# A change to a kernel

A Trainium2 kernel in raw Bass. Each change is traced through the code before it is run; then its result is given, and at the end why.

## The kernel

This version passes the check below.

~~~python
import concourse.bass as bass
from concourse import mybir
from contextlib import ExitStack
FP32 = mybir.dt.float32
FP32R = mybir.dt.float32r
INT32 = mybir.dt.int32
ALU = mybir.AluOpType
ACT = mybir.ActivationFunctionType
P = 128
B = 512
D = 128
F = 27
FP = 32
NCTX = 16
NPAIR = F * (F - 1) // 2
H1, H2 = 512, 256
J1, J2 = H1 // P, H2 // P
NL = F - 1
CH = B // P
NS = 4
NQ = P // NS
GB = 2
GRAM_M = 32 * (NS - 1) + F - 1
GF = 4
N_PICK = 9
PICK_LOW = 5
SPLIT = 15
TABLE_ROWS = 1250
RING = 10
ACT_HOT = 2
KT = 3
LOW = range(1, SPLIT)
HIGH = range(SPLIT, F)
LOW_STEPS = (len(LOW) + 3) // 4
HIGH_ROWS = [SPLIT + KT * g + KT - 1 for g in range(4)]
def high_place(n):
    return divmod(n - SPLIT, KT)
def low_place(n):
    return (n - 1) % 4, (n - 1) // 4
def pack_free_rows():
    free = [[32 - HIGH_ROWS[g], 32 * g + HIGH_ROWS[g], t] for g in range(4) for t in range(KT)]
    slots = {}
    for n in reversed(LOW):
        room = min((f for f in free if f[0] >= n), key=lambda f: f[0])
        slots[n] = (room[1], room[2])
        room[0] -= n
        room[1] += n
    ctx, row = [], 0
    for room in sorted(free, key=lambda f: -f[0]):
        k = min(room[0], NCTX - row)
        if k > 0:
            ctx.append((row, k, room[1], room[2]))
            row += k
    return slots, ctx
LOW_AT, CTX_AT = pack_free_rows()
def plan_features(rows):
    order = sorted(range(F), key=lambda f: (rows[f], f))
    picked, gathered = sorted(order[:N_PICK]), sorted(order[N_PICK:])
    n_low = SPLIT - PICK_LOW
    return picked[:PICK_LOW] + gathered[:n_low] + gathered[n_low:] + picked[PICK_LOW:]
PICK_POS = list(range(PICK_LOW)) + list(range(F - N_PICK + PICK_LOW, F))
GATHER_POS = range(PICK_LOW, F - N_PICK + PICK_LOW)
LOW_GROUPS = [range(a, min(a + GF, SPLIT)) for a in range(PICK_LOW, SPLIT, GF)]
GROUPS = LOW_GROUPS + [range(a, min(a + GF, GATHER_POS[-1] + 1)) for a in range(SPLIT, GATHER_POS[-1] + 1, GF)]
QSTEP = 8
QB = QSTEP // GB
GRAMS = [(c, q0) for c in range(CH) for q0 in range(0, NQ, QSTEP)]
GRAMS_OF_CHUNK = NQ // QSTEP
def turns(chunk, first=0, end=len(GROUPS)):
    return [("turn", chunk, k) for k in range(first, end)]
def grams(chunk, first=0, end=GRAMS_OF_CHUNK):
    return [("gram", chunk * GRAMS_OF_CHUNK + i) for i in range(first, end)]
STEPS = [("pick", i) for i in range(6)] + turns(0) + [("pick", i) for i in range(6, N_PICK)]
STEPS += grams(0) + turns(1) + grams(1) + [("layer1", 0)] + [("layer2", 0), ("layer3", 0)] + turns(2)
STEPS += grams(2) + turns(3, 0, 3) + [("layer1", 1), ("layer2", 1), ("layer3", 1)]
STEPS += turns(3, 3) + grams(3, 0, 2) + [("layer1", 2)] + grams(3, 2) + [("layer2", 2), ("layer3", 2)]
STEPS += [("layer1", 3), ("layer2", 3), ("layer3", 3)]
FILLS = [s for s in STEPS if s[0] in ("pick", "turn")]
def fill_evicted(fill):
    kind = FILLS[fill][0]
    return kind, sum(1 for s in FILLS[:fill + 1] if s[0] == kind)
def turns_evicted(chunk, k):
    return 1 + [s for s in FILLS if s[0] == "turn"].index(("turn", chunk, k))
def build(nc, ids, ids_t, tables, feature, ctx_t, w1, w1_low, b1, w2, b2, w3, out):
    with ExitStack() as stack:
        def sbuf(name, shape, dt=FP32):
            return stack.enter_context(nc.sbuf_tensor(name, shape, dt))
        def psum(name, shape):
            return stack.enter_context(nc.psum_tensor(name, shape, FP32))
        def sem(name):
            return stack.enter_context(nc.semaphore(name))
        picked = [tables[feature[pos]] for pos in PICK_POS]
        blocks = [-(-t.shape[0] // P) for t in picked]
        parts = [t.shape[0] // b for t, b in zip(picked, blocks)]
        assert all(p * b == t.shape[0] for p, b, t in zip(parts, blocks, picked))
        first_block = [sum(blocks[:i]) for i in range(N_PICK + 1)]
        max_blocks = max(blocks)
        spread = P - 16
        idx = sbuf("idx", [P, CH, F], INT32)
        ids_all = sbuf("ids_all", [P, N_PICK, B], INT32)
        row_of = {b: sbuf(f"row_of_{b}", [P, b]) for b in sorted(set(blocks))}
        minus_row = {b: sbuf(f"minus_row_{b}", [P, b]) for b in sorted(set(blocks))}
        table = sbuf("table", [P, 2, max_blocks, D])
        table_hi = sbuf("table_hi", [P, 2, max_blocks, D], FP32R)
        table_lo = sbuf("table_lo", [P, 2, max_blocks, D], FP32R)
        hot = sbuf("hot", [P, RING, B], FP32R)
        distance = sbuf("distance", [P, B])
        ident = sbuf("ident", [P, P])
        rows = sbuf("rows", [P, CH, len(GATHER_POS), D])
        emb = sbuf("emb", [P, CH, NQ, NS, FP])
        z = sbuf("z", [P, KT, B])
        z_low = sbuf("z_low", [P, LOW_STEPS, B])
        w1s = sbuf("w1s", [P, KT, H1])
        w2s = sbuf("w2s", [P, J1, H2])
        w3s = sbuf("w3s", [P, J2])
        b1s = sbuf("b1s", [P, J1])
        b2s = sbuf("b2s", [P, J2])
        h1 = sbuf("h1", [P, 2, J1, P])
        h2 = sbuf("h2", [P, 2, J2, P])
        y = sbuf("y", [1, B])
        turn_bank = [psum(f"turn_bank_{i}", [P, GF, P]) for i in range(2)]
        gram = psum("gram", [P, 2 * GB, 512])
        hidden = [psum(f"hidden_{i}", [P, 4, P]) for i in range(2)]
        low_w1 = table[:, :, :, :].rearrange("p a b d -> p (a b d)")[:, 0:LOW_STEPS * H1]
        ids_in = sem("ids_in")
        first_ids_in = sem("first_ids_in")
        other_ids_in = sem("other_ids_in")
        table_in = [sem(f"table_in_{i}") for i in range(2)]
        gathered = [[sem(f"gathered_{c}_{k}") for k in range(len(GROUPS))] for c in range(CH)]
        rows_numbered = sem("rows_numbered")
        rows_negated = sem("rows_negated")
        ident_zeroed = sem("ident_zeroed")
        ident_made = sem("ident_made")
        emb_zeroed = sem("emb_zeroed")
        z_zeroed = sem("z_zeroed")
        hi_written = sem("hi_written")
        lo_written = sem("lo_written")
        hot_dve = sem("hot_dve")
        hot_act = sem("hot_act")
        distance_written = sem("distance_written")
        hot_used = sem("hot_used")
        weights_in = sem("weights_in")
        turned = sem("turned")
        emb_act = sem("emb_act")
        emb_dve = sem("emb_dve")
        gram_done = sem("gram_done")
        z_dve = sem("z_dve")
        z_act = sem("z_act")
        low_moved = [sem(f"low_moved_{c}") for c in range(CH - 1)]
        low_w1_in = sem("low_w1_in")
        l1_done = sem("l1_done")
        h1_written = sem("h1_written")
        l2_done = sem("l2_done")
        h2_written = sem("h2_written")
        l3_done = sem("l3_done")
        y_written = sem("y_written")
        out_stored = sem("out_stored")
        n_weight_dmas = 5 + len(CTX_AT)
        block = stack.enter_context(nc.Block())
        def act_blocks(i):
            return range(blocks[i] - ACT_HOT, blocks[i])
        def hot_slot(i, k):
            return (first_block[i] + k) % RING
        def gram_quadrants(i):
            return range(0, 3) if i % 2 else range(0, 2)
        def evict_gram(copy, i, quadrants):
            c, q0 = GRAMS[i]
            bank = (i % 2) * GB
            for s in quadrants:
                src = gram[32 * s:32 * s + 32, bank:bank + GB, 0:QB * NS * NL].rearrange(
                    "p k (q s n) -> p k q s n", q=QB, s=NS)[:, :, :, s, :]
                col = c * P + s * NQ + q0
                for g in range(4):
                    steps = len(range(1 + g, SPLIT, 4))
                    dst = z_low[32 * g:32 * g + SPLIT - 1, 0:steps, col:col + QSTEP]
                    copy(dst.rearrange("p t (k q) -> p k q t", k=GB), src[0:SPLIT - 1, :, :, g:g + 4 * steps - 3:4])
                    first = SPLIT + KT * g - 1
                    dst = z[32 * g:32 * g + HIGH_ROWS[g], :, col:col + QSTEP]
                    last = copy(dst.rearrange("p t (k q) -> p k q t", k=GB),
                                src[0:HIGH_ROWS[g], :, :, first:first + KT])
            return last
        @block.sync
        def _(sp):
            def load_table(i):
                if i >= 2:
                    sp.wait_ge(lo_written, i - 1)
                view = picked[i].rearrange("(p b) d -> p b d", b=blocks[i])
                for a, e in ((0, spread), (spread, parts[i])):
                    sp.dma_start(table[a:e, i % 2, 0:blocks[i], :], view[a:e, :, :]).then_inc(table_in[i % 2], 16)
            sp.dma_start(idx[:, :, :], ids.rearrange("(c p) f -> p c f", p=P)).then_inc(ids_in, 16)
            sp.dma_start(ids_all[:, 0, :], ids_t[0:1, 0:B].to_broadcast([P, B])).then_inc(first_ids_in, 16)
            load_table(0)
            sp.dma_start(ids_all[:, 1:N_PICK, :].rearrange("p i b -> p (i b)"),
                         ids_t[0:1, B:N_PICK * B].to_broadcast([P, (N_PICK - 1) * B])).then_inc(other_ids_in, 16)
            for i in range(1, N_PICK):
                load_table(i)
            sp.dma_start(w1s[:, :, :], w1).then_inc(weights_in, 16)
            sp.dma_start(w2s[:, :, :], w2.rearrange("(t p) n -> p t n", p=P)).then_inc(weights_in, 16)
            sp.dma_start(w3s[:, :], w3).then_inc(weights_in, 16)
            sp.dma_start(b1s[:, :], b1).then_inc(weights_in, 16)
            sp.dma_start(b2s[:, :], b2).then_inc(weights_in, 16)
            sp.wait_ge(z_zeroed, 2)
            for row, k, part, t in CTX_AT:
                sp.dma_start(z[part:part + k, t, :], ctx_t[row:row + k, :]).then_inc(weights_in, 16)
            sp.wait_ge(lo_written, N_PICK)
            sp.dma_start(low_w1, w1_low).then_inc(low_w1_in, 16)
            for c in range(CH - 1):
                sp.wait_ge(z_dve, GRAMS_OF_CHUNK * (c + 1))
                sp.wait_ge(z_act, GRAMS_OF_CHUNK * (c + 1))
                cols = slice(c * P, (c + 1) * P)
                for n in LOW:
                    g, t = low_place(n)
                    part, kt = LOW_AT[n]
                    sp.dma_start(z[part:part + n, kt, cols], z_low[32 * g:32 * g + n, t, cols]).then_inc(
                        low_moved[c], 16)
            sp.wait_ge(y_written, CH)
            sp.dma_start(out, y[:, :]).then_inc(out_stored, 16)
            sp.wait_ge(out_stored, 16)
        @block.gpsimd
        def _(pool):
            for b in row_of:
                nc.gpsimd.iota(row_of[b][:, :], pattern=[[1, b]], base=0, channel_multiplier=b,
                               allow_small_or_imprecise_dtypes=True).then_inc(rows_numbered, 1)
            nc.gpsimd.memset(ident[:, :], 0.0).then_inc(ident_zeroed, 1)
            pool.wait_ge(ident_zeroed, 1)
            nc.gpsimd.affine_select(out=ident[:, :], in_=ident[:, :], compare_op=ALU.not_equal, fill=1.0,
                                    base=0, pattern=[[-1, P]], channel_multiplier=1).then_inc(ident_made, 1)
            pool.wait_ge(ids_in, 16)
            for c in range(CH):
                for k, group in enumerate(GROUPS):
                    for pos in group:
                        f = feature[pos]
                        pool.indirect_dma_start(
                            out=rows[:, c, pos - PICK_LOW, :], out_offset=None, in_=tables[f][:, :],
                            in_offset=bass.IndirectOffsetOnAxis(ap=idx[:, c, f:f + 1], axis=0),
                        ).then_inc(gathered[c][k], 16)
        @block.vector
        def _(dve):
            def make_hot(i):
                dve.wait_ge(other_ids_in if i else first_ids_in, 16)
                n = parts[i]
                for k in range(blocks[i]):
                    if k in act_blocks(i):
                        continue
                    if first_block[i] + k >= RING:
                        dve.wait_ge(hot_used, first_block[i] + k - RING + 1)
                    nc.vector.tensor_scalar(hot[0:n, hot_slot(i, k), :], ids_all[0:n, i, :],
                                            row_of[blocks[i]][0:n, k:k + 1], None, ALU.is_equal).then_inc(hot_dve, 1)
            def split_low(i):
                n = parts[i]
                dve.wait_ge(hi_written, i + 1)
                if i >= 2:
                    dve.wait_ge(hot_used, first_block[i - 1])
                nc.vector.tensor_tensor(table_lo[0:n, i % 2, 0:blocks[i], :], table[0:n, i % 2, 0:blocks[i], :],
                                        table_hi[0:n, i % 2, 0:blocks[i], :].bitcast(FP32),
                                        ALU.subtract).then_inc(lo_written, 1)
            dve.wait_ge(rows_numbered, len(row_of))
            for b in row_of:
                nc.vector.tensor_scalar(minus_row[b][:, :], row_of[b][:, :], -1.0, None,
                                        ALU.mult).then_inc(rows_negated, 1)
            make_hot(0)
            split_low(0)
            split_low(1)
            for step in STEPS:
                if step[0] == "pick":
                    i = step[1]
                    if i + 1 < N_PICK:
                        make_hot(i + 1)
                    if i + 2 < N_PICK:
                        split_low(i + 2)
                    if i == N_PICK - 4:
                        nc.vector.memset(z[:, :, :], 0.0).then_inc(z_zeroed, 1)
                        nc.vector.memset(z_low[:, :, (CH - 1) * P:B], 0.0).then_inc(z_zeroed, 1)
                    if i == N_PICK - 2:
                        nc.vector.memset(emb[:, :, :, :, F:FP].rearrange("p c q s f -> p (c q s) f"),
                                         0.0).then_inc(emb_zeroed, 1)
                elif step[0] == "turn":
                    _, c, k = step
                    group = GROUPS[k]
                    fill = FILLS.index(step)
                    dve.wait_ge(turned, turns_evicted(c, k))
                    nc.vector.tensor_copy(
                        emb[:, c, :, :, group[0]:group[-1] + 1],
                        turn_bank[fill % 2][:, 0:len(group), :].rearrange("p f (s q) -> p q s f", s=NS),
                    ).then_inc(emb_dve, 1)
                elif step[0] == "gram":
                    if step[1] == 0:
                        dve.wait_ge(z_zeroed, 2)
                    dve.wait_ge(gram_done, step[1] + 1)
                    evict_gram(nc.vector.tensor_copy, step[1], gram_quadrants(step[1])).then_inc(z_dve, 1)
        @block.scalar
        def _(act):
            def split_high(i):
                n = parts[i]
                act.wait_ge(table_in[i % 2], 32 * (i // 2 + 1))
                if i >= 2:
                    act.wait_ge(hot_used, first_block[i - 1])
                nc.scalar.copy(table_hi[0:n, i % 2, 0:blocks[i], :], table[0:n, i % 2, 0:blocks[i], :]).then_inc(
                    hi_written, 1)
            def make_hot(i):
                n = parts[i]
                act.wait_ge(other_ids_in if i else first_ids_in, 16)
                for k in act_blocks(i):
                    made = ACT_HOT * i + k - act_blocks(i)[0]
                    if first_block[i] + k >= RING:
                        act.wait_ge(hot_used, first_block[i] + k - RING + 1)
                    if made >= 1:
                        act.wait_ge(hot_act, made)
                    nc.scalar.activation(distance[0:n, :], ids_all[0:n, i, :], ACT.Abs,
                                         bias=minus_row[blocks[i]][0:n, k:k + 1]).then_inc(distance_written, 1)
                    act.wait_ge(distance_written, made + 1)
                    nc.scalar.activation(hot[0:n, hot_slot(i, k), :], distance[0:n, :], ACT.Relu,
                                         bias=1.0, scale=-1.0).then_inc(hot_act, 1)
            act.wait_ge(rows_negated, len(row_of))
            split_high(0)
            make_hot(0)
            split_high(1)
            for step in STEPS:
                if step[0] == "pick":
                    i = step[1]
                    fill = FILLS.index(step)
                    if i + 1 < N_PICK:
                        make_hot(i + 1)
                    act.wait_ge(hot_used, first_block[i + 1])
                    nc.scalar.copy(
                        emb[:, :, :, :, PICK_POS[i]],
                        turn_bank[fill % 2][:, :, :].rearrange("p c (s q) -> p c q s", s=NS)).then_inc(emb_act, 1)
                    if i + 2 < N_PICK:
                        split_high(i + 2)
                elif step[0] == "gram":
                    if step[1] == 0:
                        act.wait_ge(z_zeroed, 2)
                    act.wait_ge(gram_done, step[1] + 1)
                    evict_gram(nc.scalar.copy, step[1], range(gram_quadrants(step[1])[-1] + 1, NS)).then_inc(z_act, 1)
                elif step[0] == "layer1":
                    c = step[1]
                    if c == 0:
                        act.wait_ge(weights_in, 16 * n_weight_dmas)
                    for j in range(J1):
                        if j % 2 == 0:
                            act.wait_ge(l1_done, 2 * c + j // 2 + 1)
                        last = nc.scalar.activation(h1[:, c % 2, j, :], hidden[j // 2][:, j % 2, :], ACT.Relu,
                                                    bias=b1s[:, j:j + 1])
                    last.then_inc(h1_written, 1)
                elif step[0] == "layer2":
                    c = step[1]
                    for j in range(J2):
                        act.wait_ge(l2_done, 2 * c + j + 1)
                        last = nc.scalar.activation(h2[:, c % 2, j, :], hidden[j][:, 2, :], ACT.Relu,
                                                    bias=b2s[:, j:j + 1])
                    last.then_inc(h2_written, 1)
                elif step[0] == "layer3":
                    c = step[1]
                    act.wait_ge(l3_done, c + 1)
                    nc.scalar.copy(y[:, c * P:(c + 1) * P], hidden[0][0:1, 3, :]).then_inc(y_written, 1)
        @block.tensor
        def _(pe):
            def wait_bank(fill):
                if fill >= 2:
                    kind, count = fill_evicted(fill - 2)
                    if kind == "pick":
                        pe.wait_ge(emb_act, count)
                    else:
                        pe.wait_ge(emb_dve, count)
            pe.wait_ge(ident_made, 1)
            for step in STEPS:
                if step[0] == "pick":
                    i = step[1]
                    fill = FILLS.index(step)
                    wait_bank(fill)
                    pe.wait_ge(lo_written, i + 1)
                    n = parts[i]
                    bank = turn_bank[fill % 2][:, :, :].rearrange("p c s -> p (c s)")
                    dve_blocks = blocks[i] - ACT_HOT
                    for k in range(blocks[i]):
                        if k in act_blocks(i):
                            pe.wait_ge(hot_act, ACT_HOT * i + k - dve_blocks + 1)
                        else:
                            pe.wait_ge(hot_dve, first_block[i] - ACT_HOT * i + k + 1)
                        nc.tensor.matmul(bank, table_hi[0:n, i % 2, k, :], hot[0:n, hot_slot(i, k), :],
                                         start=(k == 0), stop=False)
                        last = nc.tensor.matmul(bank, table_lo[0:n, i % 2, k, :], hot[0:n, hot_slot(i, k), :],
                                                start=False, stop=(k == blocks[i] - 1))
                        last.then_inc(hot_used, 1)
                elif step[0] == "turn":
                    _, c, k = step
                    group = GROUPS[k]
                    fill = FILLS.index(step)
                    wait_bank(fill)
                    pe.wait_ge(gathered[c][k], 16 * len(group))
                    for pos in group:
                        last = nc.tensor.transpose(turn_bank[fill % 2][:, pos - group[0], :],
                                                   rows[:, c, pos - PICK_LOW, :], ident[:, :])
                    last.then_inc(turned, 1)
                elif step[0] == "gram":
                    i = step[1]
                    c, q0 = GRAMS[i]
                    if i == 0:
                        pe.wait_ge(emb_zeroed, 1)
                        pe.wait_ge(emb_act, N_PICK)
                    if i >= 2:
                        pe.wait_ge(z_dve, i - 1)
                        pe.wait_ge(z_act, i - 1)
                    pe.wait_ge(emb_dve, turns_evicted(c, len(GROUPS) - 1))
                    for k in range(GB):
                        for qq in range(QB):
                            q = q0 + k * QB + qq
                            last = nc.tensor.matmul(
                                gram[0:GRAM_M, (i % 2) * GB + k, qq * NS * NL:(qq + 1) * NS * NL],
                                emb[:, c, q, :, :].rearrange("p s f -> p (s f)")[:, 0:GRAM_M],
                                emb[:, c, q, :, 1:F], start=True, stop=True)
                    last.then_inc(gram_done, 1)
                elif step[0] == "layer1":
                    c = step[1]
                    cols = slice(c * P, (c + 1) * P)
                    if c == 0:
                        pe.wait_ge(weights_in, 16 * n_weight_dmas)
                    else:
                        pe.wait_ge(y_written, c)
                    pe.wait_ge(z_dve, GRAMS_OF_CHUNK * (c + 1))
                    pe.wait_ge(z_act, GRAMS_OF_CHUNK * (c + 1))
                    terms = [(w1s[:, t, :], z[:, t, cols]) for t in range(KT)]
                    if c < CH - 1:
                        pe.wait_ge(low_moved[c], 16 * len(LOW))
                    else:
                        pe.wait_ge(low_w1_in, 16)
                        terms += [(low_w1[:, t * H1:(t + 1) * H1], z_low[:, t, cols]) for t in range(LOW_STEPS)]
                    for j in range(J1):
                        for t, (w, x) in enumerate(terms):
                            last = nc.tensor.matmul(hidden[j // 2][:, j % 2, :], w[:, j * P:(j + 1) * P], x,
                                                    start=(t == 0), stop=(t == len(terms) - 1))
                        if j % 2 == 1:
                            last.then_inc(l1_done, 1)
                elif step[0] == "layer2":
                    c = step[1]
                    pe.wait_ge(h1_written, c + 1)
                    for j in range(J2):
                        for t in range(J1):
                            last = nc.tensor.matmul(hidden[j][:, 2, :], w2s[:, t, j * P:(j + 1) * P],
                                                    h1[:, c % 2, t, :], start=(t == 0), stop=(t == J1 - 1))
                        last.then_inc(l2_done, 1)
                elif step[0] == "layer3":
                    c = step[1]
                    pe.wait_ge(h2_written, c + 1)
                    for t in range(J2):
                        last = nc.tensor.matmul(hidden[0][0:1, 3, :], w3s[:, t:t + 1],
                                                h2[:, c % 2, t, :], start=(t == 0), stop=(t == J2 - 1))
                    last.then_inc(l3_done, 1)
def kernel(**inputs):
    import numpy as _np
    import concourse.bacc as _bacc
    from concourse import mybir as _mybir
    from concourse.bass_utils import run_bass_kernel_spmd as _run
    nc = _bacc.Bacc("TRN2", target_bir_lowering=False, num_devices=1)
    arrays = {}
    def dram(name, a):
        a = _np.ascontiguousarray(a)
        arrays[f"in_{name}_dram"] = a
        return nc.dram_tensor(f"in_{name}_dram", a.shape, _mybir.dt.from_np(a.dtype), kind="ExternalInput").ap()
    ids = dram("ids", inputs["ids"])
    tables = [dram(f"tbl_{f}", inputs[f"tbl_{f}"]) for f in range(F)]
    feature = plan_features([t.shape[0] for t in tables])
    ids_t = dram("ids_t", _np.asarray(inputs["ids"]).T[[feature[pos] for pos in PICK_POS]].reshape(1, N_PICK * B))
    ctx_t = dram("ctx_t", _np.asarray(inputs["dense_ctx"]).T)
    w_top1 = _np.asarray(inputs["W_top1"])
    w1_rows = _np.zeros((P, KT, H1), w_top1.dtype)
    first_pair = [f * (F - 1) - f * (f - 1) // 2 - f - 1 for f in range(F)]
    w1_low_rows = _np.zeros((P, LOW_STEPS, H1), w_top1.dtype)
    for n in range(1, F):
        part, t = LOW_AT[n] if n < SPLIT else (32 * high_place(n)[0], high_place(n)[1])
        for m in range(n):
            a, b = sorted((feature[m], feature[n]))
            w1_rows[part + m, t] = w_top1[first_pair[a] + b]
            if n < SPLIT:
                g, t_low = low_place(n)
                w1_low_rows[32 * g + m, t_low] = w_top1[first_pair[a] + b]
    w1_low = dram("W_top1_low", w1_low_rows.reshape(P, LOW_STEPS * H1))
    for row, k, part, t in CTX_AT:
        w1_rows[part:part + k, t] = w_top1[NPAIR + row:NPAIR + row + k]
    w1 = dram("W_top1", w1_rows)
    b1 = dram("b_top1", _np.asarray(inputs["b_top1"]).reshape(J1, P).T)
    w2 = dram("W_top2", inputs["W_top2"])
    b2 = dram("b_top2", _np.asarray(inputs["b_top2"]).reshape(J2, P).T)
    w3 = dram("W_top3", _np.asarray(inputs["W_top3"]).reshape(J2, P).T)
    out = nc.dram_tensor("out_0_dram", (1, B), FP32, kind="ExternalOutput").ap()
    build(nc, ids, ids_t, tables, feature, ctx_t, w1, w1_low, b1, w2, b2, w3, out)
    r = _run(nc, [arrays], core_ids=[0])
    return _np.asarray(r.results[0]["out_0_dram"]).reshape(B, 1)
~~~

## The check

Each version is built for the chip and then run in the instruction-level simulator with its race detector on. The run must end, and the outputs must be finite and agree with the reference within bounds. A version can fail by a data race, a semaphore race, a deadlock, NaN or inf, wrong values, a read of memory that it has not written, or a refusal by the build. The simulator fills memory that was never written with NaN and refuses most reads of bytes that still belong to an earlier tile.

## Change 1, to the kernel above

~~~diff
--- before.py
+++ after.py
@@ -26,7 +26,10 @@
 PICK_LOW = 5
 SPLIT = 15
 TABLE_ROWS = 1250
+IDS_PARTS = [(0, 1), (1, 3), (3, N_PICK)]
 RING = 10
+SPLITS = 3
+ROW_CHUNKS = 3
 ACT_HOT = 2
 KT = 3
 LOW = range(1, SPLIT)
@@ -64,23 +67,32 @@
 GROUPS = LOW_GROUPS + [range(a, min(a + GF, GATHER_POS[-1] + 1)) for a in range(SPLIT, GATHER_POS[-1] + 1, GF)]
 QSTEP = 8
 QB = QSTEP // GB
+MOVED = CH - 2
 GRAMS = [(c, q0) for c in range(CH) for q0 in range(0, NQ, QSTEP)]
 GRAMS_OF_CHUNK = NQ // QSTEP
 def turns(chunk, first=0, end=len(GROUPS)):
     return [("turn", chunk, k) for k in range(first, end)]
 def grams(chunk, first=0, end=GRAMS_OF_CHUNK):
     return [("gram", chunk * GRAMS_OF_CHUNK + i) for i in range(first, end)]
-STEPS = [("pick", i) for i in range(6)] + turns(0) + [("pick", i) for i in range(6, N_PICK)]
-STEPS += grams(0) + turns(1) + grams(1) + [("layer1", 0)] + [("layer2", 0), ("layer3", 0)] + turns(2)
-STEPS += grams(2) + turns(3, 0, 3) + [("layer1", 1), ("layer2", 1), ("layer3", 1)]
-STEPS += turns(3, 3) + grams(3, 0, 2) + [("layer1", 2)] + grams(3, 2) + [("layer2", 2), ("layer3", 2)]
-STEPS += [("layer1", 3), ("layer2", 3), ("layer3", 3)]
+def weave(*runs):
+    return [step for run in runs for step in run]
+def picks(first, end):
+    return [("pick", i) for i in range(first, end)]
+STEPS = weave(
+    picks(0, 4), turns(0, 0, 1), picks(4, 5), turns(0, 1, 3), picks(5, 6), turns(0, 3, 4), picks(6, 7), turns(0, 4),
+    picks(7, N_PICK),
+    grams(0, 0, 2), turns(1, 0, 1), grams(0, 2, 3), turns(1, 1, 3), grams(0, 3, 4), turns(1, 3),
+    grams(1), [("layer1", 0)], turns(2, 0, 2), [("layer2", 0)], turns(2, 2, 3), [("layer3", 0)], turns(2, 3),
+    grams(2, 0, 2), [("layer1", 1)], grams(2, 2, 3), [("layer2", 1)], grams(2, 3), [("layer3", 1)], turns(3, 0, 2),
+    [("layer1", 2)], turns(3, 2, 3), [("layer2", 2)], turns(3, 3, 4), [("layer3", 2)], turns(3, 4),
+    grams(3), [("layer1", 3), ("layer2", 3), ("layer3", 3)])
 FILLS = [s for s in STEPS if s[0] in ("pick", "turn")]
-def fill_evicted(fill):
-    kind = FILLS[fill][0]
-    return kind, sum(1 for s in FILLS[:fill + 1] if s[0] == kind)
-def turns_evicted(chunk, k):
-    return 1 + [s for s in FILLS if s[0] == "turn"].index(("turn", chunk, k))
+def on_act(step):
+    return step[0] == "pick" or step[2] % 2 == 1
+def evicted(step):
+    return sum(1 for s in FILLS[:FILLS.index(step) + 1] if on_act(s) == on_act(step))
+def turned_at(step):
+    return sum(1 for s in FILLS[:FILLS.index(step) + 1] if s[0] == "turn")
 def build(nc, ids, ids_t, tables, feature, ctx_t, w1, w1_low, b1, w2, b2, w3, out):
     with ExitStack() as stack:
         def sbuf(name, shape, dt=FP32):
@@ -101,12 +113,12 @@
         row_of = {b: sbuf(f"row_of_{b}", [P, b]) for b in sorted(set(blocks))}
         minus_row = {b: sbuf(f"minus_row_{b}", [P, b]) for b in sorted(set(blocks))}
         table = sbuf("table", [P, 2, max_blocks, D])
-        table_hi = sbuf("table_hi", [P, 2, max_blocks, D], FP32R)
-        table_lo = sbuf("table_lo", [P, 2, max_blocks, D], FP32R)
+        table_hi = sbuf("table_hi", [P, SPLITS, max_blocks, D], FP32R)
+        table_lo = sbuf("table_lo", [P, SPLITS, max_blocks, D], FP32R)
         hot = sbuf("hot", [P, RING, B], FP32R)
-        distance = sbuf("distance", [P, B])
+        distance = sbuf("distance", [P, ACT_HOT, B])
         ident = sbuf("ident", [P, P])
-        rows = sbuf("rows", [P, CH, len(GATHER_POS), D])
+        rows = sbuf("rows", [P, ROW_CHUNKS, len(GATHER_POS), D])
         emb = sbuf("emb", [P, CH, NQ, NS, FP])
         z = sbuf("z", [P, KT, B])
         z_low = sbuf("z_low", [P, LOW_STEPS, B])
@@ -123,8 +135,7 @@
         hidden = [psum(f"hidden_{i}", [P, 4, P]) for i in range(2)]
         low_w1 = table[:, :, :, :].rearrange("p a b d -> p (a b d)")[:, 0:LOW_STEPS * H1]
         ids_in = sem("ids_in")
-        first_ids_in = sem("first_ids_in")
-        other_ids_in = sem("other_ids_in")
+        ids_all_in = [sem(f"ids_all_in_{part}") for part in range(len(IDS_PARTS))]
         table_in = [sem(f"table_in_{i}") for i in range(2)]
         gathered = [[sem(f"gathered_{c}_{k}") for k in range(len(GROUPS))] for c in range(CH)]
         rows_numbered = sem("rows_numbered")
@@ -146,7 +157,7 @@
         gram_done = sem("gram_done")
         z_dve = sem("z_dve")
         z_act = sem("z_act")
-        low_moved = [sem(f"low_moved_{c}") for c in range(CH - 1)]
+        low_moved = [sem(f"low_moved_{c}") for c in range(MOVED)]
         low_w1_in = sem("low_w1_in")
         l1_done = sem("l1_done")
         h1_written = sem("h1_written")
@@ -157,12 +168,20 @@
         out_stored = sem("out_stored")
         n_weight_dmas = 5 + len(CTX_AT)
         block = stack.enter_context(nc.Block())
+        def ids_part(i):
+            return next(k for k, (a, e) in enumerate(IDS_PARTS) if a <= i < e)
         def act_blocks(i):
             return range(blocks[i] - ACT_HOT, blocks[i])
         def hot_slot(i, k):
             return (first_block[i] + k) % RING
+        def evict_turn(engine, copy, step):
+            _, c, k = step
+            group = GROUPS[k]
+            engine.wait_ge(turned, turned_at(step))
+            return copy(emb[:, c, :, :, group[0]:group[-1] + 1],
+                        turn_bank[FILLS.index(step) % 2][:, 0:len(group), :].rearrange("p f (s q) -> p q s f", s=NS))
         def gram_quadrants(i):
-            return range(0, 3) if i % 2 else range(0, 2)
+            return range(0, 2)
         def evict_gram(copy, i, quadrants):
             c, q0 = GRAMS[i]
             bank = (i % 2) * GB
@@ -187,12 +206,17 @@
                 view = picked[i].rearrange("(p b) d -> p b d", b=blocks[i])
                 for a, e in ((0, spread), (spread, parts[i])):
                     sp.dma_start(table[a:e, i % 2, 0:blocks[i], :], view[a:e, :, :]).then_inc(table_in[i % 2], 16)
+            def load_ids(part):
+                a, e = IDS_PARTS[part]
+                sp.dma_start(ids_all[:, a:e, :].rearrange("p i b -> p (i b)"),
+                             ids_t[0:1, a * B:e * B].to_broadcast([P, (e - a) * B])).then_inc(ids_all_in[part], 16)
             sp.dma_start(idx[:, :, :], ids.rearrange("(c p) f -> p c f", p=P)).then_inc(ids_in, 16)
-            sp.dma_start(ids_all[:, 0, :], ids_t[0:1, 0:B].to_broadcast([P, B])).then_inc(first_ids_in, 16)
+            load_ids(0)
             load_table(0)
-            sp.dma_start(ids_all[:, 1:N_PICK, :].rearrange("p i b -> p (i b)"),
-                         ids_t[0:1, B:N_PICK * B].to_broadcast([P, (N_PICK - 1) * B])).then_inc(other_ids_in, 16)
-            for i in range(1, N_PICK):
+            load_ids(1)
+            load_table(1)
+            load_ids(2)
+            for i in range(2, N_PICK):
                 load_table(i)
             sp.dma_start(w1s[:, :, :], w1).then_inc(weights_in, 16)
             sp.dma_start(w2s[:, :, :], w2.rearrange("(t p) n -> p t n", p=P)).then_inc(weights_in, 16)
@@ -204,7 +228,7 @@
                 sp.dma_start(z[part:part + k, t, :], ctx_t[row:row + k, :]).then_inc(weights_in, 16)
             sp.wait_ge(lo_written, N_PICK)
             sp.dma_start(low_w1, w1_low).then_inc(low_w1_in, 16)
-            for c in range(CH - 1):
+            for c in range(MOVED):
                 sp.wait_ge(z_dve, GRAMS_OF_CHUNK * (c + 1))
                 sp.wait_ge(z_act, GRAMS_OF_CHUNK * (c + 1))
                 cols = slice(c * P, (c + 1) * P)
@@ -225,19 +249,23 @@
             pool.wait_ge(ident_zeroed, 1)
             nc.gpsimd.affine_select(out=ident[:, :], in_=ident[:, :], compare_op=ALU.not_equal, fill=1.0,
                                     base=0, pattern=[[-1, P]], channel_multiplier=1).then_inc(ident_made, 1)
+            nc.gpsimd.memset(z[:, :, :], 0.0).then_inc(z_zeroed, 1)
+            nc.gpsimd.memset(z_low[:, :, MOVED * P:B], 0.0).then_inc(z_zeroed, 1)
             pool.wait_ge(ids_in, 16)
             for c in range(CH):
                 for k, group in enumerate(GROUPS):
+                    if c >= ROW_CHUNKS:
+                        pool.wait_ge(turned, turned_at(("turn", c - ROW_CHUNKS, k)))
                     for pos in group:
                         f = feature[pos]
                         pool.indirect_dma_start(
-                            out=rows[:, c, pos - PICK_LOW, :], out_offset=None, in_=tables[f][:, :],
+                            out=rows[:, c % ROW_CHUNKS, pos - PICK_LOW, :], out_offset=None, in_=tables[f][:, :],
                             in_offset=bass.IndirectOffsetOnAxis(ap=idx[:, c, f:f + 1], axis=0),
                         ).then_inc(gathered[c][k], 16)
         @block.vector
         def _(dve):
             def make_hot(i):
-                dve.wait_ge(other_ids_in if i else first_ids_in, 16)
+                dve.wait_ge(ids_all_in[ids_part(i)], 16)
                 n = parts[i]
                 for k in range(blocks[i]):
                     if k in act_blocks(i):
@@ -249,15 +277,13 @@
             def split_low(i):
                 n = parts[i]
                 dve.wait_ge(hi_written, i + 1)
-                if i >= 2:
-                    dve.wait_ge(hot_used, first_block[i - 1])
-                nc.vector.tensor_tensor(table_lo[0:n, i % 2, 0:blocks[i], :], table[0:n, i % 2, 0:blocks[i], :],
-                                        table_hi[0:n, i % 2, 0:blocks[i], :].bitcast(FP32),
+                if i >= SPLITS:
+                    dve.wait_ge(hot_used, first_block[i - SPLITS + 1])
+                nc.vector.tensor_tensor(table_lo[0:n, i % SPLITS, 0:blocks[i], :], table[0:n, i % 2, 0:blocks[i], :],
+                                        table_hi[0:n, i % SPLITS, 0:blocks[i], :].bitcast(FP32),
                                         ALU.subtract).then_inc(lo_written, 1)
+            nc.vector.memset(emb[:, :, :, :, F:FP].rearrange("p c q s f -> p (c q s) f"), 0.0).then_inc(emb_zeroed, 1)
             dve.wait_ge(rows_numbered, len(row_of))
-            for b in row_of:
-                nc.vector.tensor_scalar(minus_row[b][:, :], row_of[b][:, :], -1.0, None,
-                                        ALU.mult).then_inc(rows_negated, 1)
             make_hot(0)
             split_low(0)
             split_low(1)
@@ -268,21 +294,8 @@
                         make_hot(i + 1)
                     if i + 2 < N_PICK:
                         split_low(i + 2)
-                    if i == N_PICK - 4:
-                        nc.vector.memset(z[:, :, :], 0.0).then_inc(z_zeroed, 1)
-                        nc.vector.memset(z_low[:, :, (CH - 1) * P:B], 0.0).then_inc(z_zeroed, 1)
-                    if i == N_PICK - 2:
-                        nc.vector.memset(emb[:, :, :, :, F:FP].rearrange("p c q s f -> p (c q s) f"),
-                                         0.0).then_inc(emb_zeroed, 1)
-                elif step[0] == "turn":
-                    _, c, k = step
-                    group = GROUPS[k]
-                    fill = FILLS.index(step)
-                    dve.wait_ge(turned, turns_evicted(c, k))
-                    nc.vector.tensor_copy(
-                        emb[:, c, :, :, group[0]:group[-1] + 1],
-                        turn_bank[fill % 2][:, 0:len(group), :].rearrange("p f (s q) -> p q s f", s=NS),
-                    ).then_inc(emb_dve, 1)
+                elif step[0] == "turn" and not on_act(step):
+                    evict_turn(dve, nc.vector.tensor_copy, step).then_inc(emb_dve, 1)
                 elif step[0] == "gram":
                     if step[1] == 0:
                         dve.wait_ge(z_zeroed, 2)
@@ -293,26 +306,26 @@
             def split_high(i):
                 n = parts[i]
                 act.wait_ge(table_in[i % 2], 32 * (i // 2 + 1))
-                if i >= 2:
-                    act.wait_ge(hot_used, first_block[i - 1])
-                nc.scalar.copy(table_hi[0:n, i % 2, 0:blocks[i], :], table[0:n, i % 2, 0:blocks[i], :]).then_inc(
+                if i >= SPLITS:
+                    act.wait_ge(hot_used, first_block[i - SPLITS + 1])
+                nc.scalar.copy(table_hi[0:n, i % SPLITS, 0:blocks[i], :], table[0:n, i % 2, 0:blocks[i], :]).then_inc(
                     hi_written, 1)
             def make_hot(i):
                 n = parts[i]
-                act.wait_ge(other_ids_in if i else first_ids_in, 16)
-                for k in act_blocks(i):
-                    made = ACT_HOT * i + k - act_blocks(i)[0]
+                act.wait_ge(ids_all_in[ids_part(i)], 16)
+                for d, k in enumerate(act_blocks(i)):
+                    if i >= 1:
+                        act.wait_ge(hot_act, ACT_HOT * (i - 1) + d + 1)
+                    nc.scalar.activation(distance[0:n, d, :], ids_all[0:n, i, :], ACT.Abs,
+                                         bias=minus_row[blocks[i]][0:n, k:k + 1]).then_inc(distance_written, 1)
+                for d, k in enumerate(act_blocks(i)):
                     if first_block[i] + k >= RING:
                         act.wait_ge(hot_used, first_block[i] + k - RING + 1)
-                    if made >= 1:
-                        act.wait_ge(hot_act, made)
-                    nc.scalar.activation(distance[0:n, :], ids_all[0:n, i, :], ACT.Abs,
-                                         bias=minus_row[blocks[i]][0:n, k:k + 1]).then_inc(distance_written, 1)
-                    act.wait_ge(distance_written, made + 1)
-                    nc.scalar.activation(hot[0:n, hot_slot(i, k), :], distance[0:n, :], ACT.Relu,
+                    act.wait_ge(distance_written, ACT_HOT * i + d + 1)
+                    nc.scalar.activation(hot[0:n, hot_slot(i, k), :], distance[0:n, d, :], ACT.Relu,
                                          bias=1.0, scale=-1.0).then_inc(hot_act, 1)
+            split_high(0)
             act.wait_ge(rows_negated, len(row_of))
-            split_high(0)
             make_hot(0)
             split_high(1)
             for step in STEPS:
@@ -327,6 +340,8 @@
                         turn_bank[fill % 2][:, :, :].rearrange("p c (s q) -> p c q s", s=NS)).then_inc(emb_act, 1)
                     if i + 2 < N_PICK:
                         split_high(i + 2)
+                elif step[0] == "turn" and on_act(step):
+                    evict_turn(act, nc.scalar.copy, step).then_inc(emb_act, 1)
                 elif step[0] == "gram":
                     if step[1] == 0:
                         act.wait_ge(z_zeroed, 2)
@@ -357,11 +372,8 @@
         def _(pe):
             def wait_bank(fill):
                 if fill >= 2:
-                    kind, count = fill_evicted(fill - 2)
-                    if kind == "pick":
-                        pe.wait_ge(emb_act, count)
-                    else:
-                        pe.wait_ge(emb_dve, count)
+                    before = FILLS[fill - 2]
+                    pe.wait_ge(emb_act if on_act(before) else emb_dve, evicted(before))
             pe.wait_ge(ident_made, 1)
             for step in STEPS:
                 if step[0] == "pick":
@@ -377,9 +389,9 @@
                             pe.wait_ge(hot_act, ACT_HOT * i + k - dve_blocks + 1)
                         else:
                             pe.wait_ge(hot_dve, first_block[i] - ACT_HOT * i + k + 1)
-                        nc.tensor.matmul(bank, table_hi[0:n, i % 2, k, :], hot[0:n, hot_slot(i, k), :],
+                        nc.tensor.matmul(bank, table_hi[0:n, i % SPLITS, k, :], hot[0:n, hot_slot(i, k), :],
                                          start=(k == 0), stop=False)
-                        last = nc.tensor.matmul(bank, table_lo[0:n, i % 2, k, :], hot[0:n, hot_slot(i, k), :],
+                        last = nc.tensor.matmul(bank, table_lo[0:n, i % SPLITS, k, :], hot[0:n, hot_slot(i, k), :],
                                                 start=False, stop=(k == blocks[i] - 1))
                         last.then_inc(hot_used, 1)
                 elif step[0] == "turn":
@@ -390,18 +402,20 @@
                     pe.wait_ge(gathered[c][k], 16 * len(group))
                     for pos in group:
                         last = nc.tensor.transpose(turn_bank[fill % 2][:, pos - group[0], :],
-                                                   rows[:, c, pos - PICK_LOW, :], ident[:, :])
+                                                   rows[:, c % ROW_CHUNKS, pos - PICK_LOW, :], ident[:, :])
                     last.then_inc(turned, 1)
                 elif step[0] == "gram":
                     i = step[1]
                     c, q0 = GRAMS[i]
                     if i == 0:
                         pe.wait_ge(emb_zeroed, 1)
-                        pe.wait_ge(emb_act, N_PICK)
                     if i >= 2:
                         pe.wait_ge(z_dve, i - 1)
                         pe.wait_ge(z_act, i - 1)
-                    pe.wait_ge(emb_dve, turns_evicted(c, len(GROUPS) - 1))
+                    if q0 == 0:
+                        own = [s for s in FILLS if s[0] == "pick" or s[1] == c]
+                        pe.wait_ge(emb_act, max(evicted(s) for s in own if on_act(s)))
+                        pe.wait_ge(emb_dve, max(evicted(s) for s in own if not on_act(s)))
                     for k in range(GB):
                         for qq in range(QB):
                             q = q0 + k * QB + qq
@@ -420,7 +434,7 @@
                     pe.wait_ge(z_dve, GRAMS_OF_CHUNK * (c + 1))
                     pe.wait_ge(z_act, GRAMS_OF_CHUNK * (c + 1))
                     terms = [(w1s[:, t, :], z[:, t, cols]) for t in range(KT)]
-                    if c < CH - 1:
+                    if c < MOVED:
                         pe.wait_ge(low_moved[c], 16 * len(LOW))
                     else:
                         pe.wait_ge(low_w1_in, 16)
~~~

### Trace

1. Hunks in order.
- Constants: IDS_PARTS, SPLITS = 3, ROW_CHUNKS = 3, MOVED = CH - 2 = 2.
- STEPS is rewoven; `on_act`, `evicted` and `turned_at` replace the old counters.
- Buffers: `table_hi`/`table_lo` go to three slots, `distance` to two, `rows` to three chunks.
- Semaphores: `ids_all_in[0..2]` replace two, and `low_moved` shrinks to two.
- Helpers: `ids_part` and `evict_turn` are new, and `gram_quadrants` is always 0..1.
- Sync: ids arrive in three loads, and the z_low move covers two chunks.
- Pool: memsets of `z` and `z_low[:, :, 256:512]`; chunk 3 gathers wait on `turned`.
- Vector: the `emb` memset goes first; the `minus_row` loop with `rows_negated` is removed; the z memsets are removed; turns with even k only.
- Scalar: `make_hot` runs in two loops; `split_high(0)` goes before the `rows_negated` wait; turns with odd k are added.
- Tensor: `wait_bank`, slot indices, gram waits and the layer1 condition change.

2. Space. `low_w1` needs 4*512 elements of `table`, so max_blocks is at least 8. The picked table sizes are not printed; TABLE_ROWS = 1250 suggests 10 blocks of 125 parts. With 10, in bytes per partition: idx 432, ids_all 18432, row_of and minus_row 80, table 10240, hi and lo 30720, hot 20480, distance 4096, ident 512, rows 3*18*512 = 27648, emb 65536, z 6144, z_low 8192, w1s 6144, w2s 4096, small weights 32, h1 4096, h2 2048, y 2048. The sum is 210976. The Trainium skill's SBUF page gives 224 KiB minus 16 KiB, or about 208 KiB. It fits by about 1,800 bytes on that block count.

3. Ids. Does each `make_hot(i)` wait for its own part? i = 0 gives part 0, i = 1 and 2 part 1, i = 3..8 part 2. Each part has a semaphore of its own with one DMA adding 16, so `wait_ge(ids_all_in[ids_part(i)], 16)` means the whole part has landed.

4. Three split slots. `split_high(3)` writes slot 0, last read by pick 0, and waits `hot_used >= first_block[1]`, the last matmul of pick 0. `split_high(8)` writes slot 2, last read by pick 5, and waits first_block[6]. `table` itself stays at two slots: `load_table(2)` waits `lo_written >= 1`, and the low split follows `hi_written`, so both readers are finished. The index `i % SPLITS` is used by writers and by both matmuls.

5. `distance`. For i = 1, d = 0 the Abs waits `hot_act >= 1`, which is the Relu of i = 0, d = 0. For i = 8, d = 1 it waits 16, the last Relu of i = 7. The Relu waits `distance_written >= 2*i + d + 1`. Slot reuse and the read after write on the same engine are both covered.

6. Pool memsets. `z` and `z_low` are written by GpSimd into SBUF, which is legal, and raise `z_zeroed` to 2. The sync queue waits 2 before the context DMAs; Vector and Scalar wait 2 at gram 0. Columns 0..255 of z_low are not zeroed, but for chunks 0 and 1 only rows 0..n-1 of each place are moved, all of which the evictions wrote. Chunks 2 and 3 use z_low whole, inside columns 256..511. `c < MOVED` in layer1 agrees.

7. `rows` reuse. The chunk 3 gather of group k waits `turned >= turned_at(("turn", 0, k))`. The increment is on the last transpose of that group, and the tensor page says matmuls complete in program order. The matching reader uses `c % ROW_CHUNKS`.

8. Turn evictions. Pick 4 follows turn (0,0), with picks 0..3 in fills 0..3 and turn (0,0) in fill 4. Pick 4 is fill 5 and waits fill 3, a pick on Scalar: `emb_act >= 4`. Turn (0,1) is fill 6 and waits fill 4, k = 0 on Vector: `emb_dve >= 1`. Both counts match the engine orders. The gram wait at q0 == 0 takes the maxima for the chunk on both semaphores.

9. Gram eviction. Vector always takes quadrants 0 and 1, Scalar 2 and 3. These are different quadrants of a bank, which the PSUM page allows at the same time. GRAM_M = 122 writes partitions 0..121, and the last quadrant reads src[0:26] at most, since HIGH_ROWS ends at 26.

10. The removed block in Vector. The old code ran
`nc.vector.tensor_scalar(minus_row[b][:, :], row_of[b][:, :], -1.0, None, ALU.mult).then_inc(rows_negated, 1)`
for each b. Which waits went with it? Scalar still has `act.wait_ge(rows_negated, len(row_of))`, now after `split_high(0)`. Does another engine now write `minus_row` and add to `rows_negated`? The Pool hunk adds only the two memsets and the gather wait. The iota loop on Pool writes `row_of[b]` and adds to `rows_numbered` only. Could lines be hidden between hunks? The hunk starting at 204 maps to 228 and the one at 225 maps to 249, both an offset of 24, so the iota region between is unchanged. The remaining hunks name `rows_negated` only at that wait. No increment exists.

11. Running it. `row_of` has at least one key, so the wait asks for 1 or more, while the semaphore stays 0. Scalar issues `split_high(0)`, giving hi_written = 1, and then stops. Vector does the emb memset, its share of `make_hot(0)` and `split_low(0)`, and then `split_low(1)` waits `hi_written >= 2` for ever. Tensor passes `lo_written >= 1`, issues the Vector blocks of pick 0, and stops at `hot_act >= 1`. Sync loads tables 0, 1 and 2, then waits `lo_written >= 2` for table 3. Pool finishes the gathers of chunks 0..2 and waits `turned >= 1`. Every engine is blocked.

12. Does anything fail before the stall? Table 2 reloads slot 0 only after lo_written 1. Hot slots 0.. are first uses. `minus_row` is never read, since its first reader sits behind the wait, so the unwritten bytes are not met. Pool's z memsets have no concurrent user. The prefix shows no race.

13. Weighing. The missing increment of `rows_negated` stops Scalar on every schedule, and the other queues follow. The unwritten `minus_row` would be a second fault, but it lies behind the wait. The space total fits on the likely block count. The forecast is a hang.

Verdict before the run: it deadlocks (chance of passing: 2 in 100).

### Result

The version deadlocked.

~~~text
DeadlockException: Deadlock detected!
simulate(): machine quiescent with 23 timeline(s) still parked — deadlock:
  core 0 I-1299: parked on SemWait { wait: SyncWait { sync_type: semaphore, id: 135, ant_name: Some("hot_act"), wait_mode: sem_ge_imm, wait_value: Some(1), wait_reg: None }, receive_overhead_ns: 29 }
  core 0 I-303: parked on SemWait { wait: SyncWait { sync_type: semaphore, id: 139, ant_name: Some("turned"), wait_mode: sem_ge_imm, wait_value: Some(1), wait_reg: None }, receive_overhead_ns: 8 }
  core 0 I-374: parked on SemWait { wait: SyncWait { sync_type: semaphore, id: 132, ant_name: Some("hi_written"), wait_mode: sem_ge_imm, wait_value: Some(2), wait_reg: None }, receive_overhead_ns: 7 }
[cut]
~~~

## Trying a fix

Step 10 found it: nothing adds to rows_negated. I-1299 awaits hot_act 1, I-303 turned 1 and I-374 hi_written 2, as step 11 foresees. Restoring Vector's deleted loop supplies both the increment and minus_row; a bare increment would expose unwritten biases.

~~~diff
--- before.py
+++ after.py
@@ -285,4 +285,7 @@
             nc.vector.memset(emb[:, :, :, :, F:FP].rearrange("p c q s f -> p (c q s) f"), 0.0).then_inc(emb_zeroed, 1)
             dve.wait_ge(rows_numbered, len(row_of))
+            for b in row_of:
+                nc.vector.tensor_scalar(minus_row[b][:, :], row_of[b][:, :], -1.0, None,
+                                        ALU.mult).then_inc(rows_negated, 1)
             make_hot(0)
             split_low(0)
~~~

Each key of row_of now gives one increment after rows_numbered, so Scalar's wait can end with every bias written. The loop waits for nothing from Scalar, so no cycle arises, and it adds no buffer. The risk lies behind the old stall: the woven steps, the three-chunk rows reuse and the turn counters. Their counts agree on a reading of the queues, and the build already accepted the space. Chance of passing: 90 in 100.

The patched version passed the check.

The pass confirms that the added loop ends Scalar's wait and fills `minus_row`, and that the rewoven steps and the three-chunk `rows` reuse hold under the simulator's checks; the patched version was not run on a chip. It cures the fault. It gives up one part of the change, Vector being rid of the negation. Pool might hold that loop instead, after its iotas and a wait on `rows_numbered`; that version was not run.

## Why change 1 failed

The rule comes from the code: a wait that no increment can meet never ends. Before the change, Vector's negation both filled `minus_row` and raised `rows_negated` once per key of `row_of`, so Scalar's wait also ordered that write before the bias reads in `make_hot`.

A chip would hang too (not run there): the Trainium skill's hang page lists an unsatisfiable set of semaphore waits as a usual cause.

The trace in hindsight. The forecast was right, by the true cause. Step 10 decided it, and step 11 derived the three parked waits that the message prints. Step 2's sum recounts to 210976 bytes, about 1,800 under about 212,800, but rests on a guessed block count because table sizes are not printed; that this version reached simulation settles that it fits. Step 13's second fault, unwritten `minus_row`, is absent from the patched version, whose loop writes it. The patched version also bears out steps 3 to 9 as far as the check goes, since it differs only by the added lines.

To carry over. When a change removes a block that holds a semaphore's only increment, look at each wait on that semaphore that stays: on some engine the new code needs increments that reach its count and do not themselves depend on that wait. If the buffer that the block filled is still read, look for another writer of it too.
